# A change to a kernel

A Trainium2 kernel in Tile for eight cores. Each change is traced through the code before it is run; then its result is given, and at the end why.

## The inputs

From the reference program:

~~~python
kernel_name = 'mk_decoder_postln_d1_seqx_r4_1db7b8'
~~~

The reference program's inputs, by name, type and shape, before any split over the cores:

~~~text
x: bfloat16 [8, 512, 256]
ctx_1024: bfloat16 [8, 512, 256]
L0_attn_Wq: bfloat16 [256, 256]
L0_attn_Wkv: bfloat16 [256, 512]
L0_attn_q_g: bfloat16 [16]
L0_attn_q_b: bfloat16 [16]
L0_attn_k_g: bfloat16 [16]
L0_attn_k_b: bfloat16 [16]
L0_attn_Wwin: bfloat16 [256, 32]
L0_attn_bwin: bfloat16 [32]
L0_attn_Wout: bfloat16 [256, 256]
L0_ffn_router_w: bfloat16 [8, 256]
L0_ffn_expert_w1: bfloat16 [8, 1024, 256]
L0_ffn_expert_w2: bfloat16 [8, 256, 1024]
~~~

## The kernel

This version passes the check below.

~~~python
import concourse.bass as bass
import concourse.tile as tile
from concourse import mybir
from concourse.libnrt import PhysicalAddress, get_dma_mask_from_physical, logical_to_physical_core_id
F32 = mybir.dt.float32
BF = mybir.dt.bfloat16
AF = mybir.ActivationFunctionType
OP = mybir.AluOpType
AX = mybir.AxisListType
CORES = ("core_a", "core_b", "hbm")
NW = 17
KB = 48
EPS = 1e-5
def input_shard_spec():
    return {"x": (CORES, None, None), "ctx_1024": (CORES, None, None)}
def kernel(tc, ins, outs):
    nc = tc.nc
    ins = {k: (v[:] if len(v.shape) == 1 else v[:, :] if len(v.shape) == 2 else v[:, :, :]) for k, v in ins.items()}
    x = ins["x"].flatten_outer_dims()
    ctx = ins["ctx_1024"].flatten_outer_dims()
    out = outs[0][:, :, :]
    V, S, G, T, SY = nc.vector, nc.scalar, nc.gpsimd, nc.tensor, nc.sync
    with tc.sbuf_pool(name="cst", bufs=1) as C, \
         tc.sbuf_pool(name="wk", bufs=2) as W, \
         tc.psum_pool(name="ps", bufs=1) as PS, \
         tc.tile_pool(name="dr", bufs=1, space=bass.MemoryType.DRAM) as DR:
        class Banks:
            def __init__(self, banks):
                self.use(banks)
            def use(self, banks):
                self.banks, self.n = banks, 0
            def __call__(self, dt=F32):
                b = self.banks[self.n % len(self.banks)]
                self.n += 1
                return PS.tile([128, 512] if dt == F32 else [128, 1024], dt, tag=f"b{b}", name=f"b{b}")
        ps = Banks(list(range(8)))
        class Pinned:
            def __init__(self, engine):
                self.engine = engine
            def __getattr__(self, name):
                call = getattr(self.engine, name)
                def pinned(*a, **k):
                    r = call(*a, **k)
                    return tc.keep_in_program_order(r) if isinstance(r, bass.BassInstruction) else r
                return pinned
        V, S, T, SY = Pinned(nc.vector), Pinned(nc.scalar), Pinned(nc.tensor), Pinned(nc.sync)
        xT = C.tile([128, 2, 512], BF, name="xT")
        SY.dma_start(out=xT[:], in_=x[:, :], transpose=True)
        wkv = C.tile([128, 2, 512], BF, name="wkv")
        nc.scalar.dma_start(out=wkv[:], in_=ins["L0_attn_Wkv"].rearrange("(k p) n -> p k n", p=128))
        wwin = C.tile([128, 2, 32], BF, name="wwin")
        nc.scalar.dma_start(out=wwin[:], in_=ins["L0_attn_Wwin"].rearrange("(k p) n -> p k n", p=128))
        bwin = C.tile([1, 32], BF, name="bwin")
        nc.scalar.dma_start(out=bwin[:], in_=ins["L0_attn_bwin"].unsqueeze(0))
        wq = C.tile([128, 2, 256], BF, name="wq")
        SY.dma_start(out=wq[:], in_=ins["L0_attn_Wq"].rearrange("(k p) n -> p k n", p=128))
        gb4 = C.tile([16, 4], BF, name="gb4")
        with nc.allow_non_contiguous_dma(reason="four 16-vectors"):
            for i, nm in enumerate(["k_g", "k_b", "q_g", "q_b"]):
                SY.dma_start(out=gb4[:, i:i + 1], in_=ins["L0_attn_" + nm].unsqueeze(1))
        ident = C.tile([128, 128], BF, name="ident")
        V.memset(ident[:], 1.0)
        G.affine_select(ident[:], ident[:], pattern=[[-1, 128]], compare_op=OP.is_equal, fill=0.0, base=0, channel_multiplier=1)
        every = C.tile([128, 8, 4, 256], BF, name="every")
        flat = every[:].rearrange("p r t n -> p (r t n)")
        vr = flat[:, 0:2176].rearrange("p (b n) -> p b n", b=16)
        z = flat[:, 2176:3328].bitcast(F32).rearrange("p (t w h) -> p t w h", t=4, w=9)
        neg = flat[:, 3328:4096]
        lnc = flat[:, 4096:5120].bitcast(F32)
        rsc = flat[:, 5120:5632]
        ones = C.tile([128, 128], BF, name="ones")
        V.memset(ones[:], 1.0)
        busy = Banks([7])()
        for _ in range(32):
            T.matmul(busy[:, 0:128], ones[:], ones[:], start=True, stop=True)
        V.memset(neg, -1e9)
        bm = C.tile([128, 8, 16], BF, name="bm")
        V.memset(bm[:], 1.0 / 16)
        G.affine_select(bm[:], bm[:], pattern=[[-16, 8], [0, 16]], compare_op=OP.is_ge, fill=0.0, base=0, channel_multiplier=1)
        G.affine_select(bm[:], bm[:], pattern=[[16, 8], [0, 16]], compare_op=OP.is_ge, fill=0.0, base=15, channel_multiplier=-1)
        bmf = bm[:].rearrange("p a b -> p (a b)")
        cm = C.tile([128, 128], BF, name="cm")
        V.tensor_sub(cm[:], ident[:], bmf)
        epsc = C.tile([128, 1], F32, name="epsc")
        V.memset(epsc[:], EPS)
        nhalf = C.tile([128, 1], F32, name="nhalf")
        V.memset(nhalf[:], -0.5)
        rr = C.tile([128, 9], F32, name="rr")
        G.iota(rr[:], pattern=[[1, 9]], base=0, channel_multiplier=0, allow_small_or_imprecise_dtypes=True)
        bmc = C.tile([128, 32], BF, name="bmc")
        V.memset(bmc[:], 0.0)
        V.tensor_copy(bmc[:, 0:8], bm[:, :, 0])
        ex = C.tile([128, 4, 128], BF, name="ex")
        for n in range(4):
            V.tensor_copy(ex[:, n].rearrange("p (a b) -> p a b", a=8), ident[:, 32 * n:32 * n + 8].unsqueeze(2).broadcast_to([128, 8, 16]))
        hm = C.tile([128, 4], F32, name="hm")
        V.tensor_add(hm[:], bm[:, 0:4, 0], bm[:, 4:8, 0])
        V.tensor_scalar(hm[:], hm[:], 16.0, None, OP.mult)
        rep = C.tile([16, 8, 16], BF, name="rep")
        V.tensor_copy(rep[:], ident[0:16, 0:16].unsqueeze(1).broadcast_to([16, 8, 16]))
        zr = C.tile([8, 16, 17], BF, name="zr")
        V.memset(zr[:], 0.0)
        V.memset(zr[:, :, 16], 1.0)
        km = C.tile([128, 2, 4, 528], BF, name="km")
        V.memset(km[:, :, :, 0:8], 0.0)
        V.memset(km[:, :, :, 520:528], 0.0)
        vs = C.tile([128, 4, 2, 8, 17], BF, name="vs")
        V.memset(vs[:, :, :, :, 16], 1.0)
        eb = C.tile([128, 4, 16, 64], BF, name="eb")
        (G.memset(eb[:].rearrange("p a b c -> p (a b c)").bitcast(F32), 0.0))
        tiny = C.tile([128, 1], F32, name="tiny")
        S.activation(tiny[:], ones[:, 0:1], AF.Silu)
        pd = DR.tile([512, KB * 16], BF, name="pd")
        vd = DR.tile([528, 272], BF, name="vd")
        for t in range(4):
            S.dma_start(out=pd[t * 128:(t + 1) * 128, :], in_=neg)
        SY.dma_start(out=vd[0:8, :], in_=zr[:].rearrange("p h d -> p (h d)"))
        SY.dma_start(out=vd[520:528, :], in_=zr[:].rearrange("p h d -> p (h d)"))
        ctxT = C.tile([128, 2, 512], BF, name="ctxT")
        SY.dma_start(out=ctxT[:], in_=ctx[:, :], transpose=True)
        xtok = C.tile([128, 4, 256], BF, name="xtok")
        SY.dma_start(out=xtok[:], in_=x.rearrange("(t p) n -> p t n", p=128))
        ctok = C.tile([128, 4, 256], BF, name="ctok")
        SY.dma_start(out=ctok[:], in_=ctx.rearrange("(t p) n -> p t n", p=128))
        wout = C.tile([128, 2, 256], BF, name="wout")
        SY.dma_start(out=wout[:], in_=ins["L0_attn_Wout"].rearrange("(k p) n -> p k n", p=128))
        rw8 = C.tile([8, 256], BF, name="rw8")
        SY.dma_start(out=rw8[:], in_=ins["L0_ffn_router_w"])
        qn = C.tile([128, 2, 512], BF, name="qn")
        hbuf = C.tile([128, 2, 8, 256], BF, name="hbuf")
        hb2 = hbuf[:].rearrange("p a b c -> p a (b c)")
        cen, tm = [hb2[:, i].rearrange("p (n s) -> p n s", n=4) for i in range(2)]
        sqs = {}
        def project(i, c):
            wt = (wkv, wq)[i]
            p = ps()
            for k in range(2):
                T.matmul(p[:], wt[:, k, c * 128: (c + 1) * 128], xT[:, k, :], start=(k == 0), stop=(k == 1))
            s_ = W.tile([128, 512], BF, tag="silu", name="silu", bufs=4)
            S.activation(s_[:], p[:], AF.Silu)
            return s_
        def center(n, s_):
            pc = ps()
            T.matmul(pc[:], cm[:], s_[:], start=True, stop=True)
            if n < 2:
                V.tensor_copy(cen[:, n], pc[:])
            else:
                S.activation(cen[:, n], pc[:], AF.Copy)
            sq = W.tile([128, 512], BF, tag="sq", name="sq", bufs=4)
            V.tensor_tensor(sq[:], cen[:, n], cen[:, n], OP.mult)
            sqs[n] = sq
        sk = [project(0, c) for c in range(2)]
        pw = ps()
        for t in range(4):
            for k in range(2):
                T.matmul(pw[:, t * 32:(t + 1) * 32], xT[:, k, t * 128:(t + 1) * 128], wwin[:, k, :], start=(k == 0), stop=False)
            T.matmul(pw[:, t * 32:(t + 1) * 32], ones[0:1, :], bwin[:], start=False, stop=True)
        wp = C.tile([128, 4, 32], F32, name="wp")
        S.activation(wp[:], pw[:, 0:128].rearrange("p (t n) -> p t n", t=4), AF.Silu)
        sq_ = [project(1, c) for c in range(2)]
        th = C.tile([128, 4, 32], F32, name="th")
        S.activation(th[:], wp[:], AF.Tanh, scale=0.5)
        center(0, sk[0])
        wid = C.tile([128, 4, 16], F32, name="wid")
        V.tensor_scalar(wid[:], th[:, :, 0:16], 4.0, 4.5, OP.mult, OP.add)
        shp = C.tile([128, 4, 16], F32, name="shp")
        V.tensor_scalar(shp[:], th[:, :, 16:32], 4.75, 5.25, OP.mult, OP.add)
        pen = C.tile([128, 4, NW, 16], BF, name="pen")
        pb = C.tile([128, 4, KB, 16], BF, name="pb")
        def slopes(t):
            zt = z[:, t:t + 2]
            V.tensor_tensor(zt, wid[:, t:t + 2].unsqueeze(2).broadcast_to([128, 2, 9, 16]),
                            rr[:].unsqueeze(1).unsqueeze(3).broadcast_to([128, 2, 9, 16]), OP.subtract)
            V.tensor_tensor(zt, zt, shp[:, t:t + 2].unsqueeze(2).broadcast_to([128, 2, 9, 16]), OP.mult)
        def penalties(t):
            V.tensor_scalar(pen[:, t:t + 2, 8:17], z[:, t:t + 2], -1.0, 5000.0, OP.add, OP.mult)
            V.tensor_copy(pen[:, t:t + 2, 0:8], pen[:, t:t + 2, 16:8:-1])
            for u in (t, t + 1):
                dst = bass.AP(pd.tensor, pd.offset + u * 128 * KB * 16, [[32 * KB * 16, 4], [(KB + 1) * 16, 32], [1, NW * 16]])
                SY.dma_start(out=dst, in_=pen[:, u].rearrange("p w h -> p (w h)"))
        def band(t):
            SY.dma_start(out=pb[:, t:t + 2].rearrange("p t k h -> p t (k h)"), in_=pd[t * 128:(t + 2) * 128, :].rearrange("(t p) n -> p t n", p=128))
        slopes(0)
        center(1, sk[1])
        center(2, sq_[0])
        S.activation(z[:, 0:2], z[:, 0:2], AF.Tanh, scale=0.5)
        center(3, sq_[1])
        penalties(0)
        slopes(2)
        for t in range(0, 4, 2):
            p = ps()
            for j in range(2):
                for k in range(2):
                    T.matmul(p[:, j * 256:(j + 1) * 256], xT[:, k, (t + j) * 128:(t + j + 1) * 128], wkv[:, k, 256:512], start=(k == 0), stop=(k == 1))
            for j in range(2):
                S.activation(vs[:, t + j, :, :, 0:16].rearrange("p i j d -> p j i d"),
                             p[:, j * 256:(j + 1) * 256].rearrange("p (j i d) -> p j i d", j=8, i=2), AF.Silu)
        SY.dma_start(out=vd[8:520, :].rearrange("(t p) n -> p t n", p=128), in_=vs[:].rearrange("p t i j d -> p t (i j d)"))
        band(0)
        for i in range(2):
            vsrc = bass.AP(vd.tensor, vd.offset + 136 * i, [[272, KB], [32 * 272, 16], [1, 136]])
            SY.dma_start(out=vr[64 * i:64 * i + KB], in_=vsrc)
        gbf = C.tile([128, 4], F32, name="gbf")
        pg = ps()
        T.matmul(pg[:, 0:4], rep[:].rearrange("p a b -> p (a b)"), gb4[:], start=True, stop=True)
        V.tensor_scalar(gbf[:, 2:4], pg[:, 2:4], 0.25, None, OP.mult)
        V.tensor_copy(gbf[:, 0:2], pg[:, 0:2])
        bh = C.tile([128, 4], F32, name="bh")
        V.tensor_scalar(bh[:], hm[:], gbf[:, 1:2], None, OP.mult)
        pv = ps()
        for n in range(4):
            T.matmul(pv[32 * n:32 * n + 32, :], bmc[:], sqs[n][:], start=True, stop=True)
        S.activation(lnc, pv[:], AF.Ln, bias=epsc[:])
        def ranged(lo, hi, banks):
            w = hi - lo
            ps = Banks(banks)
            S.activation(rsc[:, lo:hi], lnc[:, lo:hi], AF.Exp, scale=-0.5)
            for c in range(2):
                pr = ps()
                for i in range(2):
                    n = 2 * i + c
                    T.matmul(pr[:, i * w:(i + 1) * w], ex[:, n, :], rsc[:, lo:hi], start=True, stop=True)
                for i in range(2):
                    n = 2 * i + c
                    V.scalar_tensor_tensor(tm[:, n, lo:hi], pr[:, i * w:(i + 1) * w], gbf[:, 2 * i:2 * i + 1], cen[:, n, lo:hi], OP.mult, OP.mult)
                for v in (2, 3, 0, 1):
                    if v == 2 or (v == 1 and lo == 0):
                        S.activation(km[:, c, v, 8 + lo:8 + hi], tm[:, c, lo:hi], AF.Identity, bias=bh[:, v:v + 1], scale=hm[:, v:v + 1])
                    else:
                        (G if v == 3 else V).tensor_scalar(km[:, c, v, 8 + lo:8 + hi], tm[:, c, lo:hi], gbf[:, 1:2], hm[:, v:v + 1], OP.add, OP.mult)
                V.tensor_scalar(qn[:, c, lo:hi], tm[:, 2 + c, lo:hi], gbf[:, 3:4], None, OP.add)
        ranged(0, 144, [5, 6])
        S.activation(z[:, 2:4], z[:, 2:4], AF.Tanh, scale=0.5)
        penalties(2)
        band(2)
        V, S, T, SY = nc.vector, nc.scalar, nc.tensor, nc.sync
        w1T = C.tile([128, 8, 2, 1024], BF, name="w1T")
        w2T = C.tile([128, 8, 8, 256], BF, name="w2T")
        for e in range(8):
            for dst, nm in ((w1T, "w1"), (w2T, "w2")):
                d = SY.dma_start(out=dst[:, e], in_=ins["L0_ffn_expert_" + nm][e], transpose=True)
                tc.keep_in_program_order(d)
        cneg = C.tile([128, 128], BF, name="cneg")
        G.memset(cneg[:], 0.0)
        G.affine_select(cneg[:], cneg[:], pattern=[[-1, 128]], compare_op=OP.is_ge, fill=-1e10, base=0, channel_multiplier=1)
        rw = C.tile([128, 2, 8], F32, name="rw")
        rwm = C.tile([8, 1], F32, name="rwm")
        V.tensor_reduce(rwm[:], rw8[:], AX.X, OP.add)
        V.tensor_scalar(rwm[:], rwm[:], 1.0 / 256, None, OP.mult)
        rwc = C.tile([8, 256], F32, name="rwc")
        V.tensor_scalar(rwc[:], rw8[:], rwm[:], None, OP.subtract)
        identf = C.tile([128, 128], F32, name="identf")
        G.tensor_copy(identf[:], ident[:])
        prw = ps()
        for k in range(2):
            T.transpose(prw[:, k * 8:(k + 1) * 8], rwc[:, k * 128:(k + 1) * 128], identf[0:8, 0:8])
        V.tensor_copy(rw[:], prw[:, 0:16].rearrange("p (k e) -> p k e", k=2))
        mean = C.tile([128, 128], BF, name="mean")
        G.memset(mean[:], 1.0 / 256)
        pm = ps()
        for k in range(2):
            T.matmul(pm[:], mean[:], ctxT[:, k, :], start=(k == 0), stop=(k == 1))
        for k in range(2):
            V.tensor_tensor(ctxT[:, k], ctxT[:, k], pm[:], OP.subtract)
        tri = C.tile([128, 128], BF, name="tri")
        G.memset(tri[:], 1.0)
        G.affine_select(tri[:], tri[:], pattern=[[1, 128]], compare_op=OP.is_ge, fill=0.0, base=0, channel_multiplier=-1)
        io = C.tile([128, 256], BF, name="io")
        G.iota(io[:], pattern=[[1, 256]], base=1, channel_multiplier=0, allow_small_or_imprecise_dtypes=True)
        tw = C.tile([128, 4, 8, 2], BF, name="tw")
        for j in range(2):
            G.iota(tw[:, j::2, :, 0], pattern=[[0, 2], [0, 8]], base=128 * j + 1, channel_multiplier=1, allow_small_or_imprecise_dtypes=True)
        Mk = C.tile([128, 4, 8], BF, name="Mk")
        x2h = C.tile([128, 4, 256], BF, name="x2h")
        x2l = C.tile([128, 4, 256], BF, name="x2l")
        ybuf = C.tile([128, 2, 2, 256], BF, name="ybuf")
        yT = C.tile([128, 2, 2, 256], BF, name="yT")
        G.memset(yT[:].rearrange("p a b c -> p (a b c)").bitcast(F32), 0.0)
        G.memset(ybuf[:].rearrange("p a b c -> p (a b c)").bitcast(F32), 0.0)
        mine = C.tile([128, 4, 256], BF, name="mine")
        def ln_stats(src):
            st = W.tile([128, 6], F32, tag="bst", name="bst", bufs=4)
            mv = W.tile([128, 2], F32, tag="bmv", name="bmv", bufs=4)
            V.bn_stats(st[:], src)
            V.bn_aggr(mv[:], st[:])
            r = W.tile([128, 1], F32, tag="r2", name="r2", bufs=4)
            V.tensor_scalar(r[:], mv[:, 1:2], EPS, None, OP.add)
            G.tensor_tensor(r[:], r[:], nhalf[:], OP.pow)
            return mv, r
        def norm(dst, src, mv, r, eng=V):
            eng.tensor_scalar(dst, src, mv[:, 0:1], r[:], OP.subtract, OP.mult)
        def transpose2(ps, dst, src, dt=BF):
            p = ps(dt=dt)
            for k in range(2):
                T.transpose(p[:, k * 128:(k + 1) * 128], src[:, k * 128:(k + 1) * 128], (ident if dt == BF else identf)[:])
            S.activation(dst, p[:, 0:256].rearrange("p (k n) -> p k n", k=2), AF.Copy)
        busy = Banks([7])()
        def warm(*srcs):
            for src in srcs:
                T.matmul(busy[:, 0:src.shape[-1]], ident[:], src, start=True, stop=True)
        def attn(t):
            ps = Banks([2 * t, 2 * t + 1] if t < 2 else [4, 5]) if t < 3 else Banks([6, 5])
            E = eb[:, t].rearrange("p (c g j) k -> p g c j k", c=2, g=2)
            pbt = pb[:, t].rearrange("p k (c g j) -> p g c j k", c=2, g=2)
            mx = W.tile([128, 2, 8], BF, tag="mx", name="mx", bufs=4)
            scs = []
            for g in range(2):
                sc = ps()
                scs.append(sc)
                T.matmul(sc[:, 0:384].rearrange("p (c j k) -> p c j k", c=2, j=4), ident[:], pbt[:, g], start=True, stop=True)
                for c in range(2):
                    for b in range(4):
                        o = t * 128 + b * 32
                        T.matmul(sc[b * 32:(b + 1) * 32, c * 192:(c + 1) * 192].rearrange("p (j k) -> p j k", j=4),
                                 qn[64 * g:64 * g + 64, c, o:o + 32], km[64 * g:64 * g + 64, c, :, o:o + KB],
                                 start=False, stop=True, skip_group_check=True)
            for g in range(2):
                s3 = scs[g][:, 0:384].rearrange("p (h k) -> p h k", k=KB)
                V.tensor_reduce(mx[:, g], s3, AX.X, OP.max, negate=True)
                T.matmul(scs[g][:, 0:384], ident[:], mx[:, g].unsqueeze(2).broadcast_to([128, 8, KB]),
                         start=False, stop=True, skip_group_check=True)
                for c in range(2):
                    S.activation(E[:, g, c, :, 0:KB], scs[g][:, c * 192:(c + 1) * 192].rearrange("p (j k) -> p j k", j=4), AF.Exp)
                yield
            E = eb[:, t]
            pt = ps(dt=BF)
            at = W.tile([128, 8, 128], BF, tag="at", name="at", bufs=3)
            for u in range(2):
                for j in range(4 * u, 4 * u + 4):
                    T.transpose(pt[:, j * 128:(j + 1) * 128], E[:, 2 * j:2 * j + 2, :].rearrange("p a k -> p (a k)"), ident[:])
            for u in range(2):
                S.activation(at[:, 4 * u:4 * u + 4], pt[:, u * 512:u * 512 + 512].rearrange("p (j n) -> p j n", j=4), AF.Copy)
            warm(*[E[:, 8 * u:8 * u + 8, :].rearrange("p a k -> p (a k)") for u in range(2)])
            yield
            pos = [ps(), ps()]
            for j in range(8):
                for i in range(2):
                    for b in range(4):
                        T.matmul(pos[i][b * 32:(b + 1) * 32, j * 17:(j + 1) * 17], at[64 * i:64 * i + KB, j, b * 32:(b + 1) * 32],
                                 vr[64 * i:64 * i + KB, 4 * t + b, j * 17:(j + 1) * 17], start=True, stop=True)
            yield
            warm(at[:, 0:4].rearrange("p j n -> p (j n)"))
            ri = W.tile([128, 2, 8], F32, tag="ri", name="ri", bufs=4)
            ob = W.tile([128, 8, 2, 16], BF, tag="ob", name="ob", bufs=4)
            for i in range(2):
                po3 = pos[i][:, 0:136].rearrange("p (h d) -> p h d", d=17)
                V.reciprocal(ri[:, i], po3[:, :, 16])
                V.tensor_tensor(ob[:, :, i], po3[:, :, 0:16], ri[:, i].unsqueeze(2).broadcast_to([128, 8, 16]), OP.mult)
            yield
            oT = W.tile([128, 2, 128], BF, tag="oT", name="oT", bufs=4)
            transpose2(ps, oT[:], ob[:].rearrange("p j i d -> p (j i d)"))
            pz = ps()
            for c in range(2):
                T.matmul(pz[:, 0:256], oT[:, c, :], wout[:, c, :], start=(c == 0), stop=(c == 1))
            yield
            tz = W.tile([128, 256], F32, tag="tz", name="tz", bufs=2)
            S.activation(tz, pz[:, 0:256], AF.Tanh, scale=0.5)
            V.scalar_tensor_tensor(tz, tz, 1.0, pz[:, 0:256], OP.add, OP.mult)
            y1 = W.tile([128, 256], F32, tag="y1", name="y1", bufs=3)
            V.scalar_tensor_tensor(y1[:], tz, 0.5, xtok[:, t, :], OP.mult, OP.add)
            yield
            y1b = W.tile([128, 256], BF, tag="y1b", name="y1b", bufs=4)
            S.activation(y1b[:], y1[:], AF.Copy)
            y1T = W.tile([128, 2, 128], BF, tag="y1T", name="y1T", bufs=4)
            transpose2(ps, y1T[:], y1b[:])
            warm(y1b[:], y1b[:])
            mv, r = ln_stats(y1[:])
            yield
            n = (t + 1) * 128
            pq = ps()
            for k in range(2):
                T.matmul(pq[:, 0:n], y1T[:, k, :], ctxT[:, k, 0:n], start=(k == 0), stop=False)
            T.matmul(pq[:, n - 128:n], ident[:], cneg[:], start=False, stop=True)
            warm(y1T[:].rearrange("p k n -> p (k n)"))
            ss = W.tile([128, 1], F32, tag="ss", name="ss", bufs=4)
            m = W.tile([128, 1], F32, tag="m", name="m", bufs=4)
            V.tensor_reduce(m[:], pq[:, 0:n], AX.X, OP.max, negate=True)
            r16 = W.tile([128, 1], F32, tag="r16", name="r16", bufs=4)
            V.tensor_scalar(r16[:], r[:], 1.0 / 16, None, OP.mult)
            V.tensor_tensor(m[:], m[:], r16[:], OP.mult)
            yield
            P = W.tile([128, 512], BF, tag="P", name="P", bufs=3)
            S.activation(P[:, 0:n], pq[:, 0:n], AF.Exp, bias=m[:], scale=r16[:], accum_out=ss[:])
            x1 = W.tile([128, 256], F32, tag="x1", name="x1", bufs=4)
            nb = W.tile([128, 1], F32, tag="nb", name="nb", bufs=4)
            V.scalar_tensor_tensor(nb[:], mv[:, 0:1], -1.0, r[:], OP.mult, OP.mult)
            S.activation(x1[:], y1[:], AF.Identity, bias=nb[:], scale=r[:])
            yield
            pt = ps(dt=BF)
            for i in range(t + 1):
                T.transpose(pt[:, i * 128:(i + 1) * 128], P[:, i * 128:(i + 1) * 128], ident[:])
            PT = W.tile([128, 512], BF, tag="PT", name="PT", bufs=2)
            S.activation(PT[:, 0:n], pt[:, 0:n], AF.Copy)
            warm(P[:, 0:n])
            passed.add(t)
            if len(passed) == 4:
                S.activation(W.tile([128, 1], BF, tag="gl", name="gl")[:], PT[:, n - 1:n], AF.Gelu)
            pa = ps()
            for i in range(t + 1):
                T.matmul(pa[:, 0:256], PT[:, i * 128:(i + 1) * 128], ctok[:, i, :], start=(i == 0), stop=(i == t))
            yield
            y2 = W.tile([128, 256], F32, tag="y2", name="y2", bufs=2)
            V.reciprocal(ss[:], ss[:])
            V.scalar_tensor_tensor(y2[:], pa[:, 0:256], ss[:], x1[:], OP.mult, OP.add)
            yield
            y2T = W.tile([128, 2, 128], F32, tag="y2T", name="y2T", bufs=2)
            transpose2(ps, y2T[:], y2[:], F32)
            mv, r = ln_stats(y2[:])
            yield
            pr_ = ps()
            for k in range(2):
                T.matmul(pr_[:, 0:8], y2T[:, k, :], rw[:, k, :], start=(k == 0), stop=(k == 1))
            rs_ = W.tile([128, 8], F32, tag="rs_", name="rs_", bufs=4)
            V.tensor_copy(rs_[:], pr_[:, 0:8])
            m8 = W.tile([128, 8], F32, tag="m8", name="m8", bufs=4)
            V.max(m8[:], rs_[:])
            V.tensor_scalar(Mk[:, t], rs_[:], m8[:, 1:2], None, OP.is_ge)
            routed.add(t)
            dd = W.tile([128, 1], F32, tag="dd", name="dd", bufs=4)
            V.tensor_sub(dd[:], m8[:, 1:2], m8[:, 0:1])
            V.tensor_tensor(dd[:], dd[:], r[:], OP.mult)
            x2 = W.tile([128, 256], F32, tag="x2", name="x2", bufs=3)
            if t < 2:
                norm(x2[:], y2[:], mv, r)
            else:
                nb = W.tile([128, 1], F32, tag="nb2", name="nb2", bufs=2)
                V.scalar_tensor_tensor(nb[:], mv[:, 0:1], -1.0, r[:], OP.mult, OP.mult)
                S.activation(x2[:], y2[:], AF.Identity, bias=nb[:], scale=r[:])
            S.activation(x2h[:, t], x2[:], AF.Copy)
            G.tensor_tensor(x2l[:, t], x2[:], x2h[:, t], OP.subtract)
            S.activation(dd[:], dd[:], AF.Tanh, scale=0.5)
            yield
            e1 = W.tile([128, 8], F32, tag="e1", name="e1", bufs=4)
            E = V if t < 2 else G
            E.tensor_scalar(e1[:], rs_[:], m8[:, 0:1], None, OP.is_equal)
            wb = W.tile([128, 1], F32, tag="wb", name="wb", bufs=4)
            E.tensor_scalar(wb[:], dd[:], 0.5, 0.5, OP.mult, OP.add)
            E.tensor_scalar(e1[:], e1[:], dd[:], None, OP.mult)
            if t < 2:
                V.scalar_tensor_tensor(tw[:, t, :, 1], Mk[:, t], wb[:], e1[:], OP.mult, OP.subtract)
            else:
                mw = W.tile([128, 8], F32, tag="mw", name="mw", bufs=2)
                G.tensor_scalar(mw[:], Mk[:, t], wb[:], None, OP.mult)
                G.tensor_tensor(tw[:, t, :, 1], mw[:], e1[:], OP.subtract)
            yield
        I32 = mybir.dt.int32
        ET = mybir.EngineType
        shc = C.tile([1, 4], I32, name="shc")
        for i, c in enumerate((1, 2, 128, 256)):
            G.memset(shc[:, i:i + 1], c)
        eps = Banks([0, 1, 2])
        Rs, pouts, xss, PTs = {}, {}, {}, {}
        opened = []
        def phases(i):
            ps = eps
            h, e = divmod(i, 8)
            rn = T.shape_register(16 * h + e)
            P = W.tile([128, 2, 256], BF, tag="Pe", name="Pe", bufs=3)
            for j in range(2):
                V.tensor_scalar(P[:, j, :], io[:], Rs[h][:, j, e:e + 1], None, OP.is_equal)
            yield
            px = ps()
            for k in range(2):
                for j in range(2):
                    T.matmul(px[:, k * 256:(k + 1) * 256].shape_from_register(rn), x2h[:, 2 * h + j, k * 128:(k + 1) * 128],
                             P[:, j, :].shape_from_register(rn), start=(j == 0), stop=(j == 1))
            pi = ps()
            for c in range(2):
                for j in range(2):
                    T.matmul(pi[:, 2 * c:2 * c + 2], P[:, j, c * 128:(c + 1) * 128], tw[:, 2 * h + j, e, :], start=(j == 0), stop=(j == 1))
            yield
            xs = W.tile([128, 2, 256], BF, tag="xs", name="xs", bufs=3)
            rv = V.shape_register(8 * h + e)
            V.tensor_copy(xs[:].shape_from_register(rv), px[:].rearrange("p (k n) -> p k n", k=2).shape_from_register(rv))
            inf = W.tile([128, 4], F32, tag="inf", name="inf", bufs=3)
            V.tensor_copy(inf[:], pi[:, 0:4])
            xss[i] = xs
            yield
            PT = W.tile([128, 2, 256], BF, tag="PT8", name="PT8", bufs=5)
            for c in range(2):
                (G if c and h and i not in (11, 12) else V).tensor_scalar(PT[:, c], io[:], inf[:, 2 * c:2 * c + 1], inf[:, 2 * c + 1:2 * c + 2], OP.is_equal, OP.mult)
            PTs[i] = PT
        def lists(h):
            t0, ps = 2 * h, eps
            pr = ps()
            for j in range(2):
                T.matmul(pr[0:1, 16:24], ones[:, 0:1], Mk[:, t0 + j], start=(j == 0), stop=(j == 1))
            for j in range(2):
                T.matmul(pr[:, j * 8:(j + 1) * 8], tri[:], Mk[:, t0 + j], start=True, stop=(j == 0))
                if j:
                    T.matmul(pr[:, 8:16], ones[:], Mk[:, t0], start=False, stop=True)
            yield
            cf = W.tile([1, 16], F32, tag="cf", name="cf")
            V.tensor_scalar(cf[:, 8:16], pr[0:1, 16:24], 128.0, 127.0, OP.is_gt, OP.mult)
            ci = W.tile([1, 20], I32, tag="ci", name="ci")
            V.tensor_copy(ci[:, 16:20], shc[:])
            V.tensor_scalar(ci[:, 0:8], pr[0:1, 16:24], 1.0, None, OP.max)
            V.tensor_scalar(ci[:, 8:16], cf[:, 8:16], 1.0, None, OP.add)
            R = W.tile([128, 2, 8], F32, tag="R", name="R", bufs=2)
            V.tensor_tensor(R[:], pr[:, 0:16].rearrange("p (t e) -> p t e", t=2), Mk[:, t0:t0 + 2], OP.mult)
            Rs[h] = R
            if h:
                yield
            else:
                opened.append(phases(0))
                next(opened[0])
            _, cnt = nc.values_load_multi_w_load_instructions(ci[:, :], engines=(ET.PE, ET.Activation, ET.DVE), min_val=1, max_val=256,
                                                              skip_runtime_bounds_check_because="the counts are clamped to 1..256")
            one, two, c128, c256 = cnt[16:20]
            for e in range(0, 8, 4):
                T.move_shape([T.shape_register(16 * h + e + i) for i in range(4)], [[(one, cnt[e + i])] for i in range(4)])
            for e in range(0, 8, 4):
                T.move_shape([T.shape_register(16 * h + 8 + e + i) for i in range(4)], [[(one, cnt[8 + e + i])] for i in range(4)])
            for e in range(0, 8, 4):
                S.move_shape([S.shape_register(16 * h + e + i) for i in range(4)], [[(one, cnt[e + i]), (c256, two)] for i in range(4)])
            for e in range(0, 8, 4):
                S.move_shape([S.shape_register(16 * h + 8 + e + i) for i in range(4)], [[(one, cnt[8 + e + i]), (c128, two)] for i in range(4)])
            yield
            if not h:
                next(opened[0])
            for e in range(0, 8, 4):
                V.move_shape([V.shape_register(8 * h + e + i) for i in range(4)], [[(one, cnt[e + i]), (c256, two)] for i in range(4)])
            yield
        def accumulator(h):
            t0 = 2 * h
            pout = Banks([3 + 4 * h])()
            pouts[h] = pout[:].rearrange("p (t n) -> p t n", t=2)
            for i, part in enumerate((x2h, x2l)):
                tc.keep_in_program_order(T.matmul(pout[:], ident[:], part[:, t0:t0 + 2].rearrange("p t n -> p (t n)"), start=(i == 0), stop=True,
                                                  skip_group_check=i > 0))
        def experts():
            ps = eps
            def start():
                d0, d1 = opened[0], phases(1)
                next(d0)
                next(d1)
                yield
                next(d1)
                while len(passed) < 4:
                    yield
                up(0)
                yield
                for g in (d1, d0, d1):
                    next(g, None)
                yield
            def dispatch(i):
                for _ in phases(i):
                    pass
            def up(i):
                h, e = divmod(i, 8)
                rn, ra, hb, xs = T.shape_register(16 * h + e), S.shape_register(16 * h + e), hbuf[:, e % 2], xss[i]
                for f in range(0, 8, 2):
                    p = ps()
                    for g in range(2):
                        for k in range(2):
                            T.matmul(p[:, g * 256:(g + 1) * 256].shape_from_register(rn), w1T[:, e, k, (f + g) * 128:(f + g + 1) * 128],
                                     xs[:, k, :].shape_from_register(rn), start=(k == 0), stop=(k == 1))
                    S.activation(hb[:, f:f + 2, :].shape_from_register(ra), p[:].rearrange("p (g n) -> p g n", g=2).shape_from_register(ra), AF.Gelu)
            def down(i):
                h, e = divmod(i, 8)
                rn, ra, hb, yt = T.shape_register(16 * h + e), S.shape_register(16 * h + e), hbuf[:, e % 2], yT[:, e % 2]
                py = ps()
                for k in range(2):
                    for f in range(8):
                        T.matmul(py[:, k * 256:(k + 1) * 256].shape_from_register(rn), w2T[:, e, f, k * 128:(k + 1) * 128],
                                 hb[:, f, :].shape_from_register(rn), start=(f == 0), stop=(f == 7))
                S.activation(yt[:].shape_from_register(ra), py[:].rearrange("p (k n) -> p k n", k=2).shape_from_register(ra), AF.Copy)
            def turn(i):
                h, e = divmod(i, 8)
                rt, rc, rv, yt, yb = (T.shape_register(16 * h + 8 + e), S.shape_register(16 * h + 8 + e),
                                      V.shape_register(8 * h + e), yT[:, e % 2], ybuf[:, e % 2])
                pt = ps()
                py = pt[:, 0:128].bitcast(BF)
                for k in range(2):
                    T.transpose(py[:, k * 128:(k + 1) * 128], yt[:, k, 0:128], ident[:])
                p1 = pt[:, 256:512]
                for k in range(2):
                    T.matmul(p1[:, k * 128:(k + 1) * 128].shape_from_register(rt), yt[:, k, 128:256], ident[:].shape_from_register(rt), start=True, stop=True)
                V.tensor_copy(yb[:, 0], py)
                S.activation(yb[:, 1].rearrange("p (k n) -> p k n", k=2).shape_from_register(rc),
                             p1.rearrange("p (k n) -> p k n", k=2).shape_from_register(rc), AF.Copy)
            def combine(i):
                h, e = divmod(i, 8)
                rc, yb, PT = T.shape_register(16 * h + 8 + e), ybuf[:, e % 2], PTs[i]
                for j in range(2):
                    T.matmul(pouts[h][:, j], PT[:, 0, j * 128:(j + 1) * 128], yb[:, 0], start=False, stop=True, skip_group_check=True)
                for j in range(2):
                    for k in range(2):
                        T.matmul(pouts[h][:, j, k * 128:(k + 1) * 128].shape_from_register(rc), PT[:, 1, j * 128:(j + 1) * 128],
                                 yb[:, 1, k * 128:(k + 1) * 128].shape_from_register(rc), start=False, stop=True, skip_group_check=True)
            def finish_(h):
                st = W.tile([128, 2, 6], F32, tag="fst", name="fst", bufs=2)
                mv = W.tile([128, 2, 2], F32, tag="fmv", name="fmv", bufs=2)
                r = W.tile([128, 2], F32, tag="fr", name="fr", bufs=2)
                nb = W.tile([128, 1], F32, tag="fnb", name="fnb", bufs=2)
                for j in range(2):
                    V.bn_stats(st[:, j], pouts[h][:, j])
                for j in range(2):
                    V.bn_aggr(mv[:, j], st[:, j])
                V.tensor_scalar(r[:], mv[:, :, 1], EPS, None, OP.add)
                G.tensor_tensor(r[:], r[:], nhalf[:].broadcast_to([128, 2]), OP.pow)
                yield
                yield
                V.scalar_tensor_tensor(nb[:], mv[:, 1, 0:1], -1.0, r[:, 1:2], OP.mult, OP.mult)
                pin = tc.keep_in_program_order
                pin(S.activation(mine[:, 2 * h + 1, :], pouts[h][:, 1], AF.Identity, bias=nb[:], scale=r[:, 1:2]))
                pin(V.tensor_scalar(mine[:, 2 * h, :], pouts[h][:, 0], mv[:, 0, 0:1], r[:, 0:1], OP.subtract, OP.mult))
                yield
            yield from start()
            pre, end = None, None
            for i in range(16):
                if i == 0:
                    order(False)
                if {2, 3} <= ready and len(ps.banks) == 3:
                    ps.banks = [0, 1, 2, 4, 5, 6]
                if i + 2 < 16:
                    dispatch(i + 2)
                    yield
                if i + 1 < 16:
                    up(i + 1)
                    yield
                if i > 1:
                    if i in (2, 10):
                        accumulator(i // 8)
                    combine(i - 2)
                    yield
                if i:
                    turn(i - 1)
                    yield
                down(i)
                yield
                if pre is None and i >= 2:
                    while not {2, 3} <= ready:
                        yield
                    pre = lists(1)
                    next(pre)
                elif pre is not None:
                    next(pre, None)
                if i == 3:
                    tc.keep_in_program_order(nc.vector.memset(every[0:1, 0, 0, 0:1], 0.0))
                if i == 9:
                    end = finish_(0)
                if end is not None:
                    next(end, None)
            combine(14)
            turn(15)
            yield
            combine(15)
            yield
            yield from finish_(1)
        def run(gens):
            live = list(gens)
            while live:
                for g in list(live):
                    if next(g, "end") == "end":
                        live.remove(g)
        def delayed(g, n):
            for _ in range(n):
                yield
            yield from g
        ready, passed, routed = set(), set(), set()
        def tile_(t):
            yield from attn(t)
            ready.add(t)
        def order(fixed):
            nonlocal V, S, T
            V, S, T = [Pinned(e) if fixed else e for e in (nc.vector, nc.scalar, nc.tensor)]
        def moe():
            while not {0, 1} <= routed:
                yield
            order(True)
            yield from lists(0)
            yield from experts()
        def ranges():
            for i, (lo, hi) in enumerate(((144, 328), (328, 512))):
                ranged(lo, hi, [2 + 2 * i, 3 + 2 * i])
                yield
            G.memset(hbuf[:].rearrange("p a b c -> p (a b c)").bitcast(F32), 0.0)
        run([tile_(0), ranges()] + [delayed(tile_(t), n) for t, n in ((1,1),(2,3),(3,4))] + [moe()])
        CH = [list(range(8))]
        ENG = [mybir.EngineType.SP, mybir.EngineType.Activation, mybir.EngineType.Pool]
        pid = nc.partition_id(engines=ENG)
        with tc.collective(replica_groups=CH, shared_outs=[every[:]], sems=5) as cc:
            for h in range(2):
                inc = [0] * 4
                for arm in tc.SwitchCoreId([mybir.EngineType.Pool], n=128):
                    r = arm.logical % 8
                    dst = logical_to_physical_core_id(arm.logical - r, arm.node_id_4, trn_type="TRN2")
                    mask = get_dma_mask_from_physical(arm.pa.phys, dst)
                    to = PhysicalAddress.from_phys(dst)
                    cc.remote_dma(every[:, r, 2 * h:2 * h + 2], mine[:, 2 * h:2 * h + 2, :], remote_sem=cc.sems[h * (1 + r // 2)],
                                  pid=to.pnc, routing_id=to.rid, dma_engine_mask=mask)
                    inc[r // 2] += bin(mask).count("1") if arm.logical < 8 else 0
                o = out.rearrange("r (t p) n -> p r t n", p=128)
                with tc.If(pid == 0):
                    if h == 0:
                        cc.wait_inc(cc.sems[0], sum(inc), acquire=[every[:, :, 0:2]])
                        for t in range(2):
                            SY.dma_start(out=o[:, :, t], in_=every[:, :, t, :])
                    else:
                        for q in range(4):
                            cc.wait_inc(cc.sems[1 + q], inc[q], acquire=[every[:, 2 * q:2 * q + 2, 2:4]])
                            for t in range(2, 4):
                                (SY, S)[q % 2].dma_start(out=o[:, 2 * q:2 * q + 2, t], in_=every[:, 2 * q:2 * q + 2, t, :])
~~~

## The check

Each version is built for the chip and then run in the instruction-level simulator with its race detector on. The run must end, and the outputs must be finite and agree with the reference within bounds. A version can fail by a data race, a semaphore race, a deadlock, NaN or inf, wrong values, a read of memory that it has not written, or a refusal by the build. The simulator fills memory that was never written with NaN and refuses most reads of bytes that still belong to an earlier tile. Tile gives a tile its slot at its first write; tiles of one tag take their slots in the order in which the code first writes them, while other ready work may be reordered; a deadlock over slots is found when the kernel is built.

## Change 1, to the kernel above

~~~diff
--- before.py
+++ after.py
@@ -676,7 +676,8 @@
                 ranged(lo, hi, [2 + 2 * i, 3 + 2 * i])
                 yield
             G.memset(hbuf[:].rearrange("p a b c -> p (a b c)").bitcast(F32), 0.0)
-        run([tile_(0), ranges()] + [delayed(tile_(t), n) for t, n in ((1,1),(2,3),(3,4))] + [moe()])
+        m = moe()
+        run([tile_(0), ranges(), delayed(tile_(1), 1), m, delayed(tile_(2), 3), m, delayed(tile_(3), 4), m])
         CH = [list(range(8))]
         ENG = [mybir.EngineType.SP, mybir.EngineType.Activation, mybir.EngineType.Pool]
         pid = nc.partition_id(engines=ENG)
~~~

### Trace

1. The diff has one hunk.
   - It binds `m = moe()` once.
   - The list handed to `run` becomes tile 0, ranges, tile 1 (delay 1), m, tile 2 (delay 3), m, tile 3 (delay 4), m. Previously moe stood once, at the end.
   - No shape, index, tag or bank constant changes. The emission order of everything in `lists(0)`, `phases` and `experts` moves against the `attn` generators. That touches banks b0 to b7, tags Pe, xs, inf and PT8, and the tiles `tw`, `Mk`, `x2h` and `x2l`.

2. Does one generator listed three times break `run`? `for g in list(live)` calls `next(m)` three times a round. At exhaustion each call returns "end" and `live.remove(g)` removes one of the three equal entries. An exhausted generator keeps giving "end", so entries left over go in the next round. There are three removals for three entries, and no ValueError. This closes on the `live.remove(g)` line.

3. Rounds by hand. The segments of `attn` up to their yields are: 1 and 2 the two g trips, 3 `at`, 4 `pos`, 5 `ob`, 6 `pz`, 7 `y1`, 8 `ln_stats`, 9 `m`, 10 `x1`, 11 `pa`, 12 `y2`, 13 `y2T`, 14 `routed.add(t)` with `x2h`/`x2l`, and 15 `tw[:, t, :, 1]`. Tile 0 runs segment k in round k. Tile 1 has delay 1, so it runs segment k in round k+1. Tile 0 therefore reaches `routed.add` in round 14 and its `tw` write in round 15. Tile 1 reaches `routed.add` in round 15 and its `tw` write in round 16.

4. moe in the old order. In round 15, after all tiles, it passes `{0, 1} <= routed` and emits the first segment of `lists(0)`. Round 16 gives the second segment. Round 17 gives the third, which executes `next(opened[0])`. Tile 1's `tw` write in round 16 came first.

5. moe in the new order, round 15:
   - After tile 1, m sees `{0, 1} <= routed`, calls `order(True)` and emits the `pr` matmuls on `Mk[:, 0]` and `Mk[:, 1]`. Both were written in segment 14, so this read is sound.
   - After tile 2, m runs the second segment: `cf`, `ci`, `R`, the one-hot `P` of `phases(0)`, the register loads and the T and S `move_shape` calls.
   - After tile 3, m runs `if not h: next(opened[0])`. This enters the second part of `phases(0)` and emits the `px` and `pi` matmuls.

6. Who has written the operands of those matmuls? `px` reads `x2h[:, 0]` and `x2h[:, 1]`, both written in segment 14, so it closes. `pi` reads `tw[:, 2 * h + j, e, :]`, which is `tw[:, 0, 0, :]` and `tw[:, 1, 0, :]`, two bf16 columns each. Column 0 comes from `G.iota(tw[:, j::2, :, 0], ...)`. Column 1 of tile 0 was written in round 15, before m. Column 1 of tile 1 comes from `V.scalar_tensor_tensor(tw[:, t, :, 1], Mk[:, t], wb[:], e1[:], ...)` in segment 15, which is round 16. No other line writes `tw[:, 1, :, 1]`, and no memset covers it.

7. Can the scheduler repair this by delaying the matmul? Dependencies follow the order in which the code traces accesses. The matmul is traced before the write, so the edge is write-after-read: the Vector write waits for the matmul. The read sees the bytes before any write on every schedule. `tw` is a single-use tile of pool `cst`, so the bytes hold the NaN fill rather than older data. The Trainium skill, in its tensor engine page, says a matmul computes `lhsT.T @ rhs`; a one-hot zero times NaN would not hide the value. Register shapes do not trim it either, as the `pi` matmul has none.

8. Does anything fail earlier, at the build?
   - The eps order stays pr b0, px b1, pi b2, then phase 1's px b0 and pi b1, then `up(0)` from b2. Phase 1's px is copied after `up(0)` is traced, but that Vector copy needs nothing from `up(0)`, so no cycle appears.
   - Tiles 0 and 1 have made their last PSUM reads, `V.tensor_copy(rs_[:], pr_[:, 0:8])`, by round 15. Tiles 2 and 3 use b4 to b6, disjoint from b0 to b2.
   - `up(0)` still waits on `while len(passed) < 4`.

9. Remaining places. `lists(1)` still sits behind `while not {2, 3} <= ready`, and `ready.add` follows segment 15, so the second half's `tw` is written first. The bank extension has the same guard. `accumulator(0)` reads `x2h` and `x2l` of tiles 0 and 1, written in segment 14. These close.

10. Weighing. The certain fault is the `pi` matmul for expert 0, which consumes `tw[:, 1, 0, 1]` one round before its only writer is traced. NaN in `inf` and `PT` would follow from it, but the unwritten read is met first. No build refusal or slot cycle was found ahead of it. The forecast is a read of never-written memory, with NaN as the alternative label.

Verdict before the run: it reads memory that it has not written, or goes out of bounds (chance of passing: 3 in 100).

### Result

The version read memory that it had not written, or went out of bounds.

~~~text
concourse.bass_interp.WorkerFailure: Worker process crashed during simulation: 1 (exit code 1), 2 (exit code 1), 3 (exit code 1), 4 (exit code 1), 5 (exit code 1), 6 (exit code 1), 7 (exit code 1), 8 (exit code 1)
Worker 1 raised RuntimeError: Attempt to read data for sbuf tensor tw_394 (id: 62) accessed memory that's partially uninitialized
(The other workers' errors are in this exception's `raised`, and on stderr.)
~~~

## Trying a fix

Steps 6 and 7 found this fault: `tw_394` is `tw`, partially uninitialized at `tw[:, 1, :, 1]` when `pi` reads it. The guard `{0, 1} <= routed` precedes that write; `lists(0)` must await `ready` before opening the matmuls, keeping the three entries.

~~~diff
--- before.py
+++ after.py
@@ -518,4 +518,6 @@
             yield
             if not h:
+                while not {0, 1} <= ready:
+                    yield
                 next(opened[0])
             for e in range(0, 8, 4):
~~~

Tile 1 writes `tw` in round 16 and enters `ready` in round 17, before the next m entry, so `pi` is traced after both writes. `up(0)` then ends round 17 and the copy of phase 1's `px` opens round 18, with no tile work between. The new risk is `order(False)` in round 18, while tile 3 still has segments 14 and 15; its banks b5 and b6 stay disjoint from eps until `ready` holds 2 and 3. A hidden slot cycle is unlikely. Chance of passing: 85 in 100.

The patched version passed the check.

The pass confirms that holding the `pi` matmuls until both `tw` columns are traced closes the unwritten read, and the check finds no other fault in the patched order; the patched version was not run on a chip. The guard cures the fault. It gives up the earlier third segment of `lists(0)`, which returns to round 17. A set filled after the `tw` write, before the last yield of `attn`, would open the guard in round 16.

## Why change 1 failed

Tile takes dependencies from the order in which accesses are traced, so a read traced before a tile's only write is never made to wait for it.

In the first kernel that read came in round 17, one round after the write. One moe step a round protected it, not a guard.

A chip would be harmed too: the later write waits for the matmul, so expert 0's gate weights for tile 1 come from stale bytes (not run).

The trace in hindsight. The forecast was right, and by the real cause. Steps 5 and 6 decided it, and both hold: the three calls in round 15, and the operand with its only writer. The message settles that an unwritten read of `tw` came first. It comes from the simulation, so the build had found no refusal or slot cycle, as step 8 said. Step 7's edge rests on Tile ordering by traced accesses.

To carry over. When a generator is stepped more often or earlier in a hand-interleaved emission loop, list every tile that its segments read and check that each read is still traced after the writes it needs. Where a guard set is to ensure this, it must be filled after the last of those writes, or before it with no yield between, not in the segment of the first ones (`Mk`, `x2h`) while `tw` follows a yield later.
